# A change to a kernel

A Trainium2 kernel in raw Bass. Each change is traced through the code before it is run; then its result is given, and at the end why.

## The inputs

From the reference program:

~~~python
kernel_name = 'mk_prb_d1_jaxref_r8_3470d4'
~~~

The reference program's inputs, by name, type and shape:

~~~text
L0_attn_inputs: float32 [4, 1024, 128]
L0_attn_Wq: float32 [128, 128]
L0_attn_bq: float32 [128]
L0_attn_Wk: float32 [128, 128]
L0_attn_bk: float32 [128]
L0_attn_Wv: float32 [128, 128]
L0_attn_bv: float32 [128]
L0_attn_Wo: float32 [128, 128]
L0_attn_bo: float32 [128]
L0_ffn_w_gate: float32 [352, 128]
L0_ffn_w_up: float32 [352, 128]
L0_ffn_w_down: float32 [128, 352]
~~~

## The kernel

This version passes the check below. Parts that the changes do not touch are left out, as marked.

~~~python
from contextlib import ExitStack
import concourse.bass as bass
from concourse import mybir
F32 = mybir.dt.float32
BF16 = mybir.dt.bfloat16
I32 = mybir.dt.int32
ALU = mybir.AluOpType
ACT = mybir.ActivationFunctionType
AX = mybir.AxisListType
P = 128
B, S, E = 4, 1024, 128
H = 16
D = E // H
I = 352
NT = B * S // P
GT = 4
NG = B * S // (GT * P)
GW = GT * P
QUADS = H // 4
KT = S // P
HALF = S // 2
UNITS = 2 * KT
NU = B * QUADS * UNITS
BLK = 16
IC = [(0, 128), (128, 128), (256, I - 256)]
LN_EPS = 1e-5
LN_TILES = [slice(0, KT), slice(KT, NT)]
SCALE = float(D) ** -0.5
# ... lines 29 to 40 left out
assert len(K_PART) == C and ROW_END <= XROWS
W_GATE, W_UP, W_DOWN = 0, 3 * P, 6 * P
W_END = 6 * P + I
PW = 2 * P
JOB_0 = W_END + PW
PI = 2 * I
NP = NT // 2
QKV_IN = 16 * 6
W_IN = 16 * 7
X_LOADS = 4
PARTS_IN = 16 * 6
GATHERED = 16 * 4
BIAS_IN = 16 * 2
MAX_IN = 16 * 2
# ... lines 55 to 64 stand in the diff
    m, c = divmod(pos, 16)
    n, half = divmod(m, 2)
    x, g, qt = c % 2, c // 8, c // 2 % 4
    return m, n // QUADS, n % QUADS, half, x, g, qt
def unit_of(U):
# ... lines 70 to 96 stand in the diff
        act[key] = len(act)
    def to_dve(*key):
        dve[key] = len(dve)
    for g in range(2):
        for name in ("xnT", "q", "k", "v"):
            to_act(name, g)
    for pos in range(LEAD):
# ... lines 104 to 110 stand in the diff
            for j in (2 * i, 2 * i + 1):
# ... lines 112 to 120 stand in the diff
    with ExitStack() as ctx:
        def sb(name, shape, dt):
            return ctx.enter_context(nc.sbuf_tensor(name, shape, dt))
        def psum(name, shape, dt):
            return ctx.enter_context(nc.psum_tensor(name, shape, dt))
# ... lines 126 to 133 left out
        wq_s, wk_s, wv_s, wo_s = (sb(n, [P, P], F32) for n in ("wq_s", "wk_s", "wv_s", "wo_s"))
# ... lines 135 to 139 left out
        gT_s = sb("gT_s", [P, I], F32)
        uT_s = sb("uT_s", [P, I], F32)
        dT_s = sb("dT_s", [P, 3 * P], F32)
        x_s = sb("x_s", [P, NT * P], F32)
# ... lines 144 to 153 left out
        q_rows = nc.dram_tensor("q_rows", [P, C, B * S], BF16, kind="Internal").ap()
        k_rows = nc.dram_tensor("k_rows", [P, C, B * S], BF16, kind="Internal").ap()
# ... lines 156 to 167 left out
        ctxT_s = sb("ctxT_s", [P, GW], F32)
        o_s = [sb(f"o_s{i}", [P, GW], F32) for i in range(2)]
        xq = sb("xq", [P, PW], F32)
        xqT = sb("xqT", [P, PW], F32)
        tanh_s = sb("tanh_s", [P, PI], F32)
        gate_s = sb("gate_s", [P, PI], F32)
        hid = sb("hid", [P, PI], F32)
        hq = sb("hq", [P, 2, 3 * P], F32)
        hqT = [sb(f"hqT{i}", [P, 3 * P], F32) for i in range(2)]
# ... lines 177 to 195 left out
        bias_in = [sem(f"bias_in{i}") for i in range(QUADS)]
# ... lines 197 to 204 left out
        gathered = [sem(f"gathered{i}") for i in range(QUADS)]
# ... lines 206 to 209 left out
        st_free = sem("st_free")
        mx_full = sem("mx_full")
        mx_free = sem("mx_free")
# ... lines 213 to 231 left out
        def bank(*key):
            i = ST[key] % 3
            return low[:, 512 * i:512 * i + 512]
        def slot(*key):
            return mx[MX[key] % 2]
# ... lines 237 to 243 left out
        def _(sp):
            for i in range(2):
                sp.sem_inc(stored[i], 16)
# ... lines 247 to 254 left out
            for dst, src in ((wq_s, wq), (wk_s, wk), (wv_s, wv)):
                sp.dma_start(dst[:], src).then_inc(qkv_in, 16)
            for dst, src in ((bq_s, bq), (bk_s, bk), (bv_s, bv)):
                sp.dma_start(dst[:], src.rearrange("(p a) -> p a", a=1)).then_inc(qkv_in, 16)
            for g in range(2, NG):
                x_load(g)
            for base, w in ((W_GATE, wg), (W_UP, wu)):
                sp.dma_start(w_all[:, base:base + 2 * P].rearrange("p (c k) -> p c k", k=P),
                             w[0:2 * P, :].rearrange("(c p) k -> p c k", p=P)).then_inc(w_in, 16)
                sp.dma_start(w_all[0:IC[2][1], base + 2 * P:base + 3 * P], w[2 * P:I, :]).then_inc(w_in, 16)
            sp.dma_start(w_all[:, W_DOWN:W_DOWN + I], wd).then_inc(w_in, 16)
            sp.dma_start(wo_s[:], wo).then_inc(w_in, 16)
            sp.dma_start(bo_s[:], bo.rearrange("(a e) -> a e", a=1).to_broadcast([P, E])).then_inc(w_in, 16)
            def part_rows(part):
                return slice(*((0, 3), (3, 5), (5, 6))[part])
            def q_part(g, part):
                to = q_rows[:, part_rows(part), g * GW:(g + 1) * GW]
                sp.dma_start(to, qk_p[g % 2][0][:, part:part + 1, :].to_broadcast([P, to.shape[1], GW])).then_inc(
                    parts_out[g % 2], 16)
            def k_parts(g, part):
                to = k_rows[:, part_rows(part), g * GW:(g + 1) * GW]
                sp.dma_start(to, qk_p[g % 2][1][:, 0:to.shape[1], :]).then_inc(parts_out[g % 2], 16)
            def parts_to_dram(g):
                sp.wait_ge(two_parts_ok, g + 1)
# ... lines 279 to 282 left out
                sp.wait_ge(parts_ok, g + 1)
                q_part(g, 2)
                k_parts(g, 0)
            def gather(b, quad):
                r0, col = 32 * quad * C, b * S
                if b:
                    sp.wait_ge(st_free, ST["exp", ((b - 1) * QUADS + quad + 1) * UNITS - 1, 3] + 1)
                for i in range(2):
                    sp.wait_ge(parts_out[i], (b + 1) * PARTS_IN)
                for to, rows in ((q_op, q_flat), (k_op, k_flat)):
                    for x in range(2):
                        sp.dma_start(to[quad][XROWS * x:XROWS * x + HROWS, :, :],
                                     rows[r0:r0 + 4 * HROWS, col:col + S].rearrange(
                                         "(g x r) s -> x r g s", g=2, x=2)[x]).then_inc(gathered[quad], 16)
            def bias_rows_in(quad):
                for x in range(2):
                    sp.dma_start(k_op[quad][XROWS * x + ROW_BIAS:XROWS * x + ROW_MAX, :, :],
                                 bias_rows[4 * quad:4 * quad + 4].rearrange("(g x) c s -> x c g s", x=2)[x]).then_inc(
                                     bias_in[quad], 16)
            def max_rows(m):
                i, quad, half = m % 2, m // 2 % QUADS, m % 2
                sp.wait_ge(st_free, ST["turn", m] + 1)
                if m >= 2:
                    sp.wait_ge(m_in[i], m // 2 * MAX_IN)
                sp.dma_start(m_rows[i].rearrange("c x g t q -> (c x g t) q"), max_t[i][:]).then_inc(m_out[i], 16)
                sp.wait_ge(m_out[i], (m // 2 + 1) * 16)
                for part in range(2):
                    sp.dma_start(q_op[quad][ROW_MAX + part:P:XROWS, :, half * HALF:(half + 1) * HALF],
# ... lines 311 to 317 stand in the diff
            sp.dma_start(bias_rows, bias_p).then_inc(bias_out, 16)
            sp.wait_ge(ones_ok, 1)
            sp.wait_ge(bias_out, 16)
            for quad in range(QUADS):
                bias_rows_in(quad)
            for g in range(2):
                parts_to_dram(g)
# ... lines 325 to 343 stand in the diff
        @block.gpsimd
        def _(pool):
            steps = [0]
            def mark(ins):
                steps[0] += 1
                ins.then_inc(pool_step, 1)
            def settle():
                pool.wait_ge(pool_step, steps[0])
            def link(ins):
                mark(ins)
                settle()
            link(nc.gpsimd.memset(ident[:], 0.0))
            nc.gpsimd.affine_select(out=ident[:], in_=ident[:], compare_op=ALU.not_equal, fill=1.0, base=0,
                                    pattern=[[-1, P]], channel_multiplier=1).then_inc(ident_ok, 1)
            link(nc.gpsimd.memset(slope[:], 0.0))
            for h in range(H):
                link(nc.gpsimd.affine_select(out=slope[:], in_=slope[:], compare_op=ALU.not_equal, fill=SLOPES[h],
# ... lines 361 to 381 left out
            nc.gpsimd.tensor_scalar(bv_w[:], ident[:], 0.0, bv_s[:, 0:1], ALU.mult, ALU.add).then_inc(bv_ok, 1)
            def scale_to_grid(job):
                pool.wait_ge(inv_ok, job + 1)
                if job == 0:
                    n = W_END // BLK
                    mark(nc.gpsimd.tensor_tensor(blocks(zb[:, 0:W_END]), blocks(w_all[:]), spread(inv[:, 0:n]), ALU.mult))
                    mark(nc.gpsimd.tensor_tensor(blocks(zb[:, W_END:JOB_0]), blocks(pair_x(0)),
                                                 spread(inv[:, n:n + PW // BLK]), ALU.mult))
                else:
                    n = PI // BLK
                    mark(nc.gpsimd.tensor_tensor(blocks(zb[:, 0:PI]), blocks(hid[:]), spread(inv[:, 0:n]), ALU.mult))
                    if job < NP:
                        mark(nc.gpsimd.tensor_tensor(blocks(zb[:, PI:PI + PW]), blocks(pair_x(job)),
                                                     spread(inv[:, n:n + PW // BLK]), ALU.mult))
                settle()
                pool.sem_inc(z_ok, 1)
            def round_on_grid(job):
                w = job_cols(job)
                z, m = zb[:, 0:w], mb[:, 0:w]
                pool.wait_ge(pow_ok, job + 1)
                link(nc.gpsimd.tensor_scalar(m, m, 1.0, ROUND, ALU.max, ALU.mult))
                link(nc.gpsimd.tensor_tensor(z, z, m, ALU.add))
                link(nc.gpsimd.tensor_tensor(z, z, m, ALU.subtract))
                n = PI // BLK
                if job == 0:
                    n = W_END // BLK
                    mark(nc.gpsimd.tensor_tensor(blocks(w_all[:]), blocks(z[:, 0:W_END]), spread(sc[:, 0:n]), ALU.mult))
                    link(nc.gpsimd.tensor_tensor(blocks(xq[:]), blocks(z[:, W_END:JOB_0]),
                                                 spread(sc[:, n:n + PW // BLK]), ALU.mult))
                else:
                    if job >= 2:
                        pool.wait_ge(st_full, ST["hT", job - 2, 1] + 1)
                    mark(nc.gpsimd.tensor_tensor(
                        hq[:, :, 0:I].rearrange("p t (n k) -> p t n k", k=BLK),
                        z[:, 0:PI].rearrange("p (t n k) -> p t n k", t=2, k=BLK),
                        sc[:, 0:n].rearrange("p (t n) -> p t n", t=2).unsqueeze(3).to_broadcast([P, 2, n // 2, BLK]),
                        ALU.mult))
                    if job < NP:
                        pool.wait_ge(st_full, ST["xT", job - 1] + 1)
                        mark(nc.gpsimd.tensor_tensor(blocks(xq[:]), blocks(z[:, PI:PI + PW]),
                                                     spread(sc[:, n:n + PW // BLK]), ALU.mult))
                    settle()
                pool.sem_inc(quant_ok, 1)
            def add_bias(b):
                pool.wait_ge(bo_ok, 1)
                for i in range(2):
                    group = x_s[:, b * S + i * GW:b * S + (i + 1) * GW].rearrange("p (t e) -> p t e", e=E)
                    ins = nc.gpsimd.tensor_tensor(group, group, bo_s[:].unsqueeze(1).to_broadcast([P, GT, E]), ALU.add)
# ... lines 430 to 439 left out
            def three_parts(g, j, name):
                i = g % 2
                f, r, p = qk_f[i][j][:], qk_r[i][j][:], qk_p[i][j]
                pool.wait_ge(st_free, ST[name, g] + 1)
                if j == 0:
                    pool.wait_ge(parts_out[i], g // 2 * PARTS_IN)
                link(nc.gpsimd.tensor_copy(p[:, 0, :], f))
                link(nc.gpsimd.tensor_tensor(r, f, p[:, 0, :], ALU.subtract))
                link(nc.gpsimd.tensor_copy(p[:, 1, :], r))
                link(nc.gpsimd.tensor_tensor(p[:, 2, :], r, p[:, 1, :], ALU.subtract))
# ... lines 450 to 452 left out
            def swish(p):
                pool.wait_ge(st_free, ST["gate", p, 1] + 1)
                link(nc.gpsimd.tensor_scalar(tanh_s[:], tanh_s[:], 1.0, None, ALU.add))
                nc.gpsimd.tensor_tensor(gate_s[:], tanh_s[:], gate_s[:], ALU.mult).then_inc(swish_ok, 1)
            scale_to_grid(0)
            round_on_grid(0)
            link(nc.gpsimd.memset(v_op[1][:], 0.0))
            nc.gpsimd.memset(v_op[1][:, :, :, D:D + 1], 1.0).then_inc(v_zero_ok, 1)
            for U in range(NU):
# ... lines 462 to 481 stand in the diff
                act.wait_ge(var_ok, part + 1)
                ln_part = ln[:, :, LN_TILES[part]]
                nc.scalar.activation(ln_part[:, 1, :], ln_part[:, 0, :], ACT.Sqrt).then_inc(std_ok, 1)
            def full(*key):
                act.wait_ge(st_full, ST[key] + 1)
            def normalize(g):
                for t in range(GT):
                    ins = nc.scalar.activation(xn_s[0][:, (g * GT + t) * P:(g * GT + t + 1) * P],
                                               x_s[:, (g * GT + t) * P:(g * GT + t + 1) * P], ACT.Identity,
                                               scale=rstd[:, g * GT + t:g * GT + t + 1],
                                               bias=nmr[:, g * GT + t:g * GT + t + 1])
                ins.then_inc(xn_ok, 1)
            def keep_xnT(g):
                full("xnT", g)
                if g >= 2:
                    act.wait_ge(st_full, ST["v", g - 2] + 1)
                nc.scalar.copy(xnT_s[g % 2][:], bank("xnT", g)).then_inc(st_free, 1)
            def keep_q(g):
                full("q", g)
                if g >= 2:
                    act.wait_ge(parts_ok, g - 1)
                if g < 2:
                    nc.scalar.activation(qk_p[g][0][:, 0, :], bank("q", g), ACT.Identity, bias=bqs_s[:, 0:1], scale=SCALE)
                nc.scalar.activation(qk_f[g % 2][0][:], bank("q", g), ACT.Identity, bias=bqs_s[:, 0:1],
                                     scale=SCALE).then_inc(st_free, 1)
            def keep_k(g):
                full("k", g)
                if g < 2:
                    nc.scalar.activation(qk_p[g][1][:, 0, :], bank("k", g), ACT.Identity, bias=bk_s[:, 0:1])
                nc.scalar.activation(qk_f[g % 2][1][:], bank("k", g), ACT.Identity, bias=bk_s[:, 0:1]).then_inc(st_free, 1)
            def keep_v(g):
                b, i = g // 2, g % 2
                full("v", g)
                act.wait_ge(v_zero_ok, min(b, 1) + 1)
                if b >= 2:
                    act.wait_ge(pv_done, (b - 1) * QUADS * UNITS)
                nc.scalar.copy(v_op[b % 2][:, i * GT:(i + 1) * GT, :, 0:D].rearrange("p t h d -> p (t h) d"),
                               bank("v", g).rearrange("p (c d) -> p c d", d=D)).then_inc(st_free, 1)
            def exponential(U, j):
                if U < NU:
                    x, g = HEAD[j]
                    full("exp", U, j)
                    nc.scalar.activation(probs[U % 3][:, 2 * g + x, :], bank("exp", U, j), ACT.Exp).then_inc(st_free, 1)
            def keep_turn(m):
                full("turn", m)
# ... lines 527 to 532 stand in the diff
            act.wait_ge(bqs_ok, 1)
            act.wait_ge(ln_ok, 1)
            normalize(0)
            keep_xnT(0)
            normalize(1)
            keep_q(0)
            keep_k(0)
            keep_v(0)
            keep_xnT(1)
            keep_q(1)
            keep_k(1)
            keep_v(1)
# ... lines 545 to 551 stand in the diff
                    exponential(U, j)
                    if j == 0 and U % KT == 1 and U > KT:
                        m = U // KT - 1
                        act.wait_ge(pv_done, U - 1)
# ... lines 556 to 603 stand in the diff
            def mark(ins):
                count[0] += 1
                ins.then_inc(dve_step, 1)
            def settle():
                dve.wait_ge(dve_step, count[0])
            def link(ins):
                mark(ins)
                settle()
            def full(*key):
                dve.wait_ge(mx_full, MX[key] + 1)
            def norm_stats(part):
                tiles = LN_TILES[part]
                for load in range(tiles.start * X_LOADS // NT, tiles.stop * X_LOADS // NT):
                    dve.wait_ge(x_in[load], 16 * NG // X_LOADS)
                    for t in range(load * NT // X_LOADS, (load + 1) * NT // X_LOADS):
                        mark(nc.vector.bn_stats(stats[:, t, :], x_s[:, t * P:(t + 1) * P]))
# ... lines 620 to 623 left out
                nc.vector.tensor_scalar(ln[:, 0, tiles], mv[:, tiles, 1], LN_EPS, None, ALU.add).then_inc(var_ok, 1)
            def norm_scale(part):
# ... lines 626 to 635 left out
                nc.vector.tensor_scalar(nmr[:, tiles], w1, -1.0, None, ALU.mult).then_inc(ln_ok, 1)
# ... lines 637 to 643 left out
            def two_parts(g):
                for j, name in ((0, "q"), (1, "k")):
                    dve.wait_ge(st_free, ST[name, g] + 1)
# ... lines 647 to 649 left out
            def block_maxima(job):
                if job == 0:
                    dve.wait_ge(w_in, W_IN)
                    dve.wait_ge(pad_ok, 2)
                    n = W_END // BLK
                    mark(nc.vector.tensor_reduce(am[:, 0:n], blocks(w_all[:]), AX.X, ALU.max, apply_absolute_value=True))
                    dve.wait_ge(xn_ok, 1)
                    mark(nc.vector.tensor_reduce(am[:, n:n + PW // BLK], blocks(pair_x(0)), AX.X, ALU.max,
                                                 apply_absolute_value=True))
                else:
                    n = PI // BLK
                    mark(nc.vector.tensor_reduce(am[:, 0:n], blocks(hid[:]), AX.X, ALU.max, apply_absolute_value=True))
                    if job < NP:
                        dve.wait_ge(xn_ok, job // 4 * 2 + job % 4 // 2 + 1)
                        mark(nc.vector.tensor_reduce(am[:, n:n + PW // BLK], blocks(pair_x(job)), AX.X, ALU.max,
                                                     apply_absolute_value=True))
# ... lines 666 to 682 left out
            def reduce_chunk(pos):
                m, b, quad, half, x, g, qt = chunk(pos)
                to = neg_max[m % 2][:, 8 * x + 4 * g + qt:8 * x + 4 * g + qt + 1]
                full("max", pos)
                nc.vector.tensor_reduce(to, slot("max", pos)[:], AX.X, ALU.max, negate=True).then_inc(mx_free, 1)
                if pos % 16 == 15:
                    dve.wait_ge(mx_free, MX["max", pos] + 1)
                    if m >= 2:
                        dve.wait_ge(st_full, ST["turn", m - 2] + 1)
                    link(nc.vector.tensor_copy(neg_parts[m % 2][:, 0:16], neg_max[m % 2][:]))
                    nc.vector.tensor_tensor(neg_parts[m % 2][:, 16:32], neg_max[m % 2][:], neg_parts[m % 2][:, 0:16],
                                            ALU.subtract).then_inc(parts_max_ok, 1)
# ... lines 695 to 712 stand in the diff
                    heads = slot("pvT", p)[:, 0:512].rearrange("p (t h c) -> p t h c", h=4, c=32)
                    if b >= 2 and quad == 0 and half == 0:
                        dve.wait_ge(st_full, ST["ctxT", 2 * b - 3] + 1)
                    link(nc.vector.reciprocal(pv_r[:].rearrange("p (t h) -> p t h", h=4), heads[:, :, :, D]))
                    nc.vector.tensor_tensor(
                        ctx_s[b % 2][:, 4 * half:4 * half + 4, 32 * quad:32 * quad + 32].rearrange(
                            "p t (h d) -> p t h d", d=D), heads[:, :, :, 0:D],
# ... lines 720 to 730 stand in the diff
                    dve.sem_inc(mx_free, 1)
                    dve.sem_inc(bo_ok, 1)
            mark(nc.vector.memset(v_op[0][:], 0.0))
            norm_stats(0)
            norm_scale(0)
            settle()
# ... lines 737 to 743 left out
            norm_scale(1)
            block_maxima(0)
            block_scales(0)
            block_inverses(0)
            for pos in range(LEAD):
# ... lines 749 to 755 stand in the diff
                        job_on_vector(job)
# ... lines 757 to 768 stand in the diff
                if ST[key] >= 3:
                    pe.wait_ge(st_free, ST[key] - 2)
            def free_slot(*key):
                if MX[key] >= 2:
                    pe.wait_ge(mx_free, MX[key] - 1)
            def project(name, g):
                i = g % 2
                free_bank(name, g)
                if name == "xnT":
                    pe.wait_ge(xn_ok, g + 1)
                    for t in range(GT):
                        c = (i * GT + t) * P
                        ins = nc.tensor.transpose(bank("xnT", g)[:, t * P:(t + 1) * P], xn_s[g // 2 % 2][:, c:c + P], ident[:])
                    ins.then_inc(st_full, 1)
                    return
                pe.wait_ge(st_free, ST["xnT", g] + 1)
# ... lines 785 to 792 left out
            def half_chunk(pos, kh):
                m, b, quad, half, x, g, qt = chunk(pos)
# ... lines 795 to 797 left out
                if pos % 32 == 0 and kh == 0:
                    pe.wait_ge(bias_in[quad], BIAS_IN)
                    pe.wait_ge(gathered[quad], (b + 1) * GATHERED)
# ... lines 801 to 803 left out
                if kh == 1:
                    ins.then_inc(mx_full, 1)
            def turn(m):
# ... lines 807 to 809 left out
                nc.tensor.transpose(bank("turn", m)[0:32, 0:64].bitcast(BF16), neg_parts[m % 2][:],
                                    ident_b[:]).then_inc(st_full, 1)
            def score(U, j):
                b, quad, half, kt = unit_of(U)
# ... lines 814 to 819 left out
                nc.tensor.matmul(bank("exp", U, j), k_op[quad][r, g, kt * P:(kt + 1) * P],
                                 q_op[quad][r, g, half * HALF:(half + 1) * HALF], start=True, stop=True).then_inc(st_full, 1)
            def value_product(U):
                b, quad, half, kt = unit_of(U)
                if kt == 0 and U:
                    pe.wait_ge(pv_kept, U // KT)
                if U % (QUADS * UNITS) == 0:
                    pe.wait_ge(st_free, ST["v", 2 * b + 1] + 1)
                pe.wait_ge(st_free, ST["exp", U, 3] + 1)
                for hh in range(4):
                    ins = nc.tensor.matmul(pv[32 * hh:32 * hh + 32, :], v_op[b % 2][:, kt, 4 * quad + hh, :],
                                           probs[U % 3][:, hh, :], start=(kt == 0), stop=(kt == KT - 1),
                                           tile_position=(0, 32 * hh))
                ins.then_inc(pv_done, 1)
            def job_on_array(job):
                kind, p = job[0], job[1] if len(job) > 1 else 0
                if kind == "xT":
                    free_bank("xT", p)
                    pe.wait_ge(quant_ok, p + 1)
                    for t in range(2):
                        ins = nc.tensor.transpose(bank("xT", p)[:, t * P:(t + 1) * P], xq[:, t * P:(t + 1) * P], ident[:])
                    ins.then_inc(st_full, 1)
                elif kind == "gate":
                    t = job[2]
                    free_bank("gate", p, t)
                    pe.wait_ge(st_free, max(ST["xT", p], ST["gT",]) + 1)
# ... lines 846 to 857 stand in the diff
                    pe.wait_ge(quant_ok, p + 2)
                    for c in range(3):
                        ins = nc.tensor.transpose(bank("hT", p, t)[:, c * P:(c + 1) * P], hq[:, t, c * P:(c + 1) * P],
# ... lines 861 to 872 stand in the diff
                elif kind == "turn":
                    turn(p)
                elif kind == "pvT":
                    free_slot("pvT", p)
                    pe.wait_ge(pv_kept, p + 1)
                    for t in range(4):
                        ins = nc.tensor.transpose(slot("pvT", p)[:, t * P:(t + 1) * P], pv_s[:, t * P:(t + 1) * P], ident[:])
                    ins.then_inc(mx_full, 1)
                elif kind == "ctxT":
                    free_bank("ctxT", p)
                    pe.wait_ge(mx_free, MX["pvT", p // 2 * 8 + 6 + p % 2] + 1)
                    for t in range(4):
                        ins = nc.tensor.transpose(bank("ctxT", p)[:, t * P:(t + 1) * P],
# ... lines 886 to 895 stand in the diff
                    free_slot("bvo")
                    pe.wait_ge(bv_ok, 1)
                    pe.wait_ge(w_in, W_IN)
                    nc.tensor.matmul(slot("bvo")[:, 0:P], bv_w[:], wo_s[:], start=True, stop=True).then_inc(mx_full, 1)
                elif kind in ("gT", "uT"):
                    free_bank(kind)
                    pe.wait_ge(quant_ok, 1)
                    base = W_GATE if kind == "gT" else W_UP
                    for c, (i0, n) in enumerate(IC):
                        ins = nc.tensor.transpose(bank(kind)[:, i0:i0 + n], w_all[0:n, base + c * P:base + (c + 1) * P],
                                                  ident[0:n, 0:n])
                    ins.then_inc(st_full, 1)
                elif kind == "dT":
                    free_bank("dT")
                    pe.wait_ge(quant_ok, 1)
                    for c, (i0, n) in enumerate(IC):
                        ins = nc.tensor.transpose(bank("dT")[0:n, c * P:(c + 1) * P],
# ... lines 913 to 915 left out
            project("xnT", 0)
# ... lines 917 to 920 left out
            for name in ("xnT", "q", "k", "v"):
                project(name, 1)
            for pos in range(LEAD):
                for kh in range(2):
# ... lines 925 to 931 stand in the diff
                        if pos < CHUNKS:
# ... lines 933 to 939 stand in the diff
                for job in end(U):
                    job_on_array(job)
_INS = ["L0_attn_inputs", "L0_attn_Wq", "L0_attn_bq", "L0_attn_Wk", "L0_attn_bk", "L0_attn_Wv", "L0_attn_bv",
        "L0_attn_Wo", "L0_attn_bo", "L0_ffn_w_gate", "L0_ffn_w_up", "L0_ffn_w_down"]
_OUTS = [((B, S, E), "float32")]
def kernel(**inputs):
# ... lines 946 to 951 left out
    for name in _INS:
        a = _np.ascontiguousarray(inputs[name])
        arrays[f"in_{name}_dram"] = a
        args.append(nc.dram_tensor(f"in_{name}_dram", a.shape, _mybir.dt.from_np(a.dtype), kind="ExternalInput").ap())
    for i, (shape, dtype) in enumerate(_OUTS):
        dt = _mybir.dt.from_np(_np.dtype(dtype))
        args.append(nc.dram_tensor(f"out_{i}_dram", shape, dt, kind="ExternalOutput").ap())
# ... lines 959 to 961 left out
~~~

## The check

Each version is built for the chip and then run in the instruction-level simulator with its race detector on. The run must end, and the outputs must be finite and agree with the reference within bounds. A version can fail by a data race, a semaphore race, a deadlock, NaN or inf, wrong values, a read of memory that it has not written, or a refusal by the build. The simulator fills memory that was never written with NaN and refuses most reads of bytes that still belong to an earlier tile. The race detector takes semaphore waits and drains, with what follows from them, as order. Queue order serves between TensorE's matmuls and transposes, except in the row-tile case below; on another engine it does not order a compute instruction's write after an earlier compute instruction's read, whatever the distance. It also counts as data races, when nothing orders them, two engines on one PSUM bank and 32-partition quadrant, reads included; two matmuls from different row tiles of one tiling mode into one bank and quadrant; and two Pool instructions in which different Q7 cores both read or both write the same 16 partitions, the cores being counted from each operand's start partition. A wait on an engine's compute instruction covers its earlier compute instructions. Most reads of SBUF or PSUM bytes last written under another tensor's name are refused, padding included.

## Change 1, to the kernel above

~~~diff
--- before.py
+++ after.py
@@ -55,10 +55,9 @@
 LEAD = 23
 CHUNKS = 2 * B * QUADS * UNITS
 HALVES = 2 * B * QUADS
-def ffn_unit(p):
-    return 10 + 15 * p
-def group_unit(g):
-    return 19 + 60 * (g // 2 - 1) + 15 * (g % 2)
+FFN_FIRST, FFN_STEP = 4, 15
+MIDDLE = ("gate", "q", "k", "v", "gT", "uT", "dT", "bvo")
+IN_DVE_RING = ("up", "down", "pvT", "wo", "bvo")
 def turn_unit(m):
     return (16 * m + 15 - LEAD) // 2 + 1
 def chunk(pos):
@@ -70,27 +69,57 @@
     n, u = divmod(U, UNITS)
     return n // QUADS, n % QUADS, u // KT, u % KT
 HEAD = ((1, 0), (1, 1), (0, 0), (0, 1))
-def extras(U):
-    out = []
-    p, f = divmod(U - ffn_unit(0), ffn_unit(1) - ffn_unit(0))
-    if 0 <= p < NP:
-        out += {0: [("xT", p)], 1: [("gate", p, 0)], 2: [("gate", p, 1)], 5: [("up", p)], 12: [("hT", p, 0)],
-                13: [("hT", p, 1)], 14: [("down", p)]}.get(f, [])
-    for g in range(2, NG):
-        out += {0: [("xnT", g)], 1: [("q", g)], 2: [("k", g)], 9: [("v", g)]}.get(U - group_unit(g), [])
-    out += [("turn", m) for m in range(LEAD // 16, HALVES) if turn_unit(m) == U]
-    m, f = U // KT - 1, U % KT
-    if m >= 0:
-        out += [("pvT", m)] * (f == 2)
-        if m // 2 % QUADS == QUADS - 1:
-            out += {4: [("ctxT", m // 8 * 2 + m % 2)], 5: [("wo", m // 8 * 2 + m % 2)]}.get(f, [])
-    out += {0: [("bvo",)], 7: [("gT",)], 8: [("uT",)], 9: [("dT",)]}.get(U, [])
-    return out
-IN_DVE_RING = ("up", "down", "pvT", "wo", "bvo")
+def norm_unit(b):
+    return 1 if b == 1 else 60 * b - 59
+def parts_unit(g):
+    return 60 * (g // 2 - 1) + 16 + 15 * (g % 2)
+def plan():
+    at, busy = {}, set()
+    def put(first, *job):
+        place = job[0] in MIDDLE
+        while (first, place) in busy:
+            first += 1
+        busy.add((first, place))
+        at[job] = first
+        return first
+    for U, job in enumerate(("bvo", "gT", "uT", "dT")):
+        put(U, job)
+    for m in range(HALVES):
+        if m >= LEAD // 16:
+            put(turn_unit(m), "turn", m)
+        put(KT * (m + 1) + 2, "pvT", m)
+    x_at = put(FFN_FIRST, "xT", 0)
+    for p in range(NP):
+        U = put(x_at + 1, "gate", p, 0)
+        U = put(U + 1, "gate", p, 1)
+        U = put(U + 2, "up", p, 0)
+        up = put(U + 1, "up", p, 1)
+        if p + 1 < NP:
+            x_at = put(max(FFN_FIRST + FFN_STEP * (p + 1), up + 7), "xT", p + 1)
+        U = put(up + 7, "hT", p, 0)
+        U = put(U + 1, "hT", p, 1)
+        U = put(U + 1, "down", p, 0)
+        put(U + 1, "down", p, 1)
+    for b in range(1, B):
+        for g in (2 * b, 2 * b + 1):
+            U = norm_unit(b) + 1 + 8 * (g % 2)
+            for name in ("xnT", "q", "k"):
+                U = put(U + 1, name, g)
+            assert U < parts_unit(g)
+            put(max(U, QUADS * UNITS * (b - 1) + 2) + 1, "v", g)
+    for hb in range(2 * B):
+        U = put(at["pvT", hb // 2 * 8 + 6 + hb % 2] + 1, "ctxT", hb)
+        for i in range(2):
+            U = put(max(U, at["down", 2 * hb + 1, 1]) + 1, "wo", hb, i)
+    return at
+AT = plan()
+JOBS = {}
+for _job, _unit in AT.items():
+    JOBS.setdefault(_unit, []).append(_job)
 def middle(U):
-    return [job for job in extras(U) if job[0] in IN_DVE_RING]
+    return [job for job in JOBS.get(U, ()) if job[0] in MIDDLE]
 def end(U):
-    return [job for job in extras(U) if job[0] not in IN_DVE_RING]
+    return [job for job in JOBS.get(U, ()) if job[0] not in MIDDLE]
 def rings():
     act, dve = {}, {}
     def to_act(*key):
@@ -104,7 +133,9 @@
         to_dve("max", pos)
         if pos == 17:
             to_act("turn", 0)
-    for U in range(NU + KT):
+    def to_ring(job):
+        (to_dve if job[0] in IN_DVE_RING else to_act)(*job)
+    for U in range(NU + 2 * KT):
         for i in range(2):
             if LEAD + 2 * U + i < CHUNKS:
                 to_dve("max", LEAD + 2 * U + i)
@@ -112,9 +143,9 @@
                 if U < NU:
                     to_act("exp", U, j)
             for job in middle(U) if i == 0 else ():
-                to_dve(*job)
+                to_ring(job)
         for job in end(U):
-            to_act(*job)
+            to_ring(job)
     return act, dve
 ST, MX = rings()
 def attn_ffn(nc, x, wq, bq, wk, bk, wv, bv, wo, bo, wg, wu, wd, out):
@@ -311,7 +342,7 @@
                                  m_rows[i][part].rearrange("x g t q -> x g (t q)")).then_inc(m_in[i], 16)
             def store(hb):
                 g, i = hb, hb % 2
-                sp.wait_ge(mx_free, MX["wo", hb] + 1)
+                sp.wait_ge(mx_free, MX["wo", hb, 1] + 1)
                 sp.dma_start(out_tok[g * GT:(g + 1) * GT].rearrange("t p e -> p t e"),
                              o_s[i].rearrange("p (t e) -> p t e", e=E)).then_inc(stored[i], 16)
             sp.wait_ge(bias_ok, 1)
@@ -325,19 +356,19 @@
             for quad in range(QUADS):
                 gather(0, quad)
             max_rows(0)
-            for U in range(NU + KT):
-                for m in range(LEAD // 16, HALVES):
-                    if turn_unit(m) + 1 == U:
-                        max_rows(m)
+            for U in range(NU + 2 * KT):
+                for job in end(U - 1):
+                    if job[0] == "turn":
+                        max_rows(job[1])
                 for g in range(2, NG):
-                    if group_unit(g) + 8 == U:
+                    if parts_unit(g) + 4 == U:
                         parts_to_dram(g)
                 for b in range(1, B):
                     for quad in range(QUADS):
-                        if max(group_unit(2 * b + 1) + 9, (b - 1) * QUADS * UNITS + (quad + 1) * UNITS + 1) == U:
+                        if max(parts_unit(2 * b + 1) + 5, (b - 1) * QUADS * UNITS + (quad + 1) * UNITS + 1) == U:
                             gather(b, quad)
-                for job in extras(U - 1):
-                    if job[0] == "wo":
+                for job in end(U - 1):
+                    if job[0] == "wo" and job[2] == 1:
                         store(job[1])
             for i in range(2):
                 sp.wait_ge(stored[i], 16 + 16 * NG // 2)
@@ -462,20 +493,19 @@
                 b, u = divmod(U, QUADS * UNITS)
                 if u == 2:
                     add_bias(b)
+                for p in range(NP):
+                    if U == AT["gate", p, 1] + 1:
+                        swish(p)
+                    if U == AT["up", p, 1] + 1:
+                        scale_to_grid(p + 1)
+                    if U == AT["up", p, 1] + 3:
+                        round_on_grid(p + 1)
                 for g in range(2, NG):
-                    if U == group_unit(g) - 2:
+                    if U == norm_unit(g // 2):
                         normalize(g)
-                    if U == group_unit(g) + 4:
+                    if U == parts_unit(g):
                         three_parts(g, 0, "q")
-                    if U == group_unit(g) + 4:
                         three_parts(g, 1, "k")
-                for p in range(NP):
-                    if U == ffn_unit(p) + 3:
-                        swish(p)
-                    if U == ffn_unit(p) + 6:
-                        scale_to_grid(p + 1)
-                    if U == ffn_unit(p) + 8:
-                        round_on_grid(p + 1)
         @block.scalar
         def _(act):
             def std(part):
@@ -527,6 +557,48 @@
                 if m >= 2:
                     act.wait_ge(m_out[m % 2], m // 2 * 16)
                 nc.scalar.copy(max_t[m % 2][:], bank("turn", m)[0:32, 0:64].bitcast(BF16)).then_inc(st_free, 1)
+            def job_on_scalar(job):
+                kind, p = job[0], job[1] if len(job) > 1 else 0
+                if kind == "xT":
+                    full("xT", p)
+                    if p:
+                        act.wait_ge(mx_full, MX["up", p - 1, 1] + 1)
+                    nc.scalar.copy(xqT[:], bank("xT", p)[:, 0:PW]).then_inc(st_free, 1)
+                elif kind == "gate":
+                    t = job[2]
+                    full("gate", p, t)
+                    if p:
+                        act.wait_ge(mx_free, MX["up", p - 1, 1] + 1)
+                    nc.scalar.activation(tanh_s[:, t * I:(t + 1) * I], bank("gate", p, t)[:, 0:I], ACT.Tanh, scale=0.5)
+                    nc.scalar.copy(gate_s[:, t * I:(t + 1) * I], bank("gate", p, t)[:, 0:I]).then_inc(st_free, 1)
+                elif kind == "hT":
+                    t = job[2]
+                    full("hT", p, t)
+                    if p:
+                        act.wait_ge(mx_full, MX["down", p - 1, t] + 1)
+                    nc.scalar.copy(hqT[t][:], bank("hT", p, t)[:, 0:3 * P]).then_inc(st_free, 1)
+                elif kind == "xnT":
+                    keep_xnT(p)
+                elif kind == "q":
+                    keep_q(p)
+                elif kind == "k":
+                    keep_k(p)
+                elif kind == "v":
+                    keep_v(p)
+                elif kind == "turn":
+                    keep_turn(p)
+                elif kind == "ctxT":
+                    full("ctxT", p)
+                    if p:
+                        act.wait_ge(mx_full, MX["wo", p - 1, 1] + 1)
+                    nc.scalar.copy(ctxT_s[:], bank("ctxT", p)).then_inc(st_free, 1)
+                elif kind in ("gT", "uT"):
+                    full(kind)
+                    nc.scalar.copy((gT_s if kind == "gT" else uT_s)[:], bank(kind)[:, 0:I]).then_inc(st_free, 1)
+                elif kind == "dT":
+                    full("dT")
+                    nc.scalar.copy(dT_s[:, 0:2 * P], bank("dT")[:, 0:2 * P])
+                    nc.scalar.copy(dT_s[0:96, 2 * P:3 * P], bank("dT")[0:96, 2 * P:3 * P]).then_inc(st_free, 1)
             std(0)
             act.wait_ge(qkv_in, QKV_IN)
             nc.scalar.mul(bqs_s[:], bq_s[:], SCALE).then_inc(bqs_ok, 1)
@@ -545,7 +617,7 @@
             std(1)
             nc.scalar.activation(exp_warm[:], bqs_s[:], ACT.Exp)
             keep_turn(0)
-            for U in range(NU + KT):
+            for U in range(NU + 2 * KT):
                 if 3 <= U < NU:
                     act.wait_ge(pv_done, U - 2)
                 for j in range(4):
@@ -556,48 +628,10 @@
                         if m:
                             act.wait_ge(mx_full, MX["pvT", m - 1] + 1)
                         nc.scalar.copy(pv_s[:], pv).then_inc(pv_kept, 1)
+                    for job in middle(U) if j == 1 else ():
+                        job_on_scalar(job)
                 for job in end(U):
-                    kind, p = job[0], job[1] if len(job) > 1 else 0
-                    if kind == "xT":
-                        full("xT", p)
-                        if p:
-                            act.wait_ge(mx_full, MX["up", p - 1] + 1)
-                        nc.scalar.copy(xqT[:], bank("xT", p)[:, 0:PW]).then_inc(st_free, 1)
-                    elif kind == "gate":
-                        t = job[2]
-                        full("gate", p, t)
-                        if p:
-                            act.wait_ge(mx_free, MX["up", p - 1] + 1)
-                        nc.scalar.activation(tanh_s[:, t * I:(t + 1) * I], bank("gate", p, t)[:, 0:I], ACT.Tanh, scale=0.5)
-                        nc.scalar.copy(gate_s[:, t * I:(t + 1) * I], bank("gate", p, t)[:, 0:I]).then_inc(st_free, 1)
-                    elif kind == "hT":
-                        t = job[2]
-                        full("hT", p, t)
-                        if p:
-                            act.wait_ge(mx_full, MX["down", p - 1] + 1)
-                        nc.scalar.copy(hqT[t][:], bank("hT", p, t)[:, 0:3 * P]).then_inc(st_free, 1)
-                    elif kind == "xnT":
-                        keep_xnT(p)
-                    elif kind == "q":
-                        keep_q(p)
-                    elif kind == "k":
-                        keep_k(p)
-                    elif kind == "v":
-                        keep_v(p)
-                    elif kind == "turn":
-                        keep_turn(p)
-                    elif kind == "ctxT":
-                        full("ctxT", p)
-                        if p:
-                            act.wait_ge(mx_full, MX["wo", p - 1] + 1)
-                        nc.scalar.copy(ctxT_s[:], bank("ctxT", p)).then_inc(st_free, 1)
-                    elif kind in ("gT", "uT"):
-                        full(kind)
-                        nc.scalar.copy((gT_s if kind == "gT" else uT_s)[:], bank(kind)[:, 0:I]).then_inc(st_free, 1)
-                    elif kind == "dT":
-                        full("dT")
-                        nc.scalar.copy(dT_s[:, 0:2 * P], bank("dT")[:, 0:2 * P])
-                        nc.scalar.copy(dT_s[0:96, 2 * P:3 * P], bank("dT")[0:96, 2 * P:3 * P]).then_inc(st_free, 1)
+                    job_on_scalar(job)
         @block.vector
         def _(dve):
             count = [0]
@@ -695,18 +729,21 @@
             def job_on_vector(job):
                 kind, p = job[0], job[1] if len(job) > 1 else 0
                 if kind == "up":
-                    full("up", p)
+                    t = job[2]
+                    full("up", p, t)
                     dve.wait_ge(swish_ok, p + 1)
                     dve.wait_ge(z_ok, p + 1)
-                    link(nc.vector.scalar_tensor_tensor(
-                        hid.rearrange("p (t c) -> p t c", c=I), gate_s.rearrange("p (t c) -> p t c", c=I), 0.5,
-                        slot("up", p)[:].rearrange("p (t c) -> p t c", c=512)[:, :, 0:I], ALU.mult, ALU.mult))
+                    half = slice(t * I, (t + 1) * I)
+                    mark(nc.vector.scalar_tensor_tensor(hid[:, half], gate_s[:, half], 0.5, slot("up", p, t)[:, 0:I],
+                                                        ALU.mult, ALU.mult))
+                    settle()
                     dve.sem_inc(mx_free, 1)
                 elif kind == "down":
-                    full("down", p)
+                    t = job[2]
+                    full("down", p, t)
                     dve.wait_ge(xb_ok, p // 4 + 1)
-                    to = x_s[:, p * PW:(p + 1) * PW]
-                    nc.vector.tensor_tensor(to, slot("down", p)[:, 0:PW], to, ALU.add).then_inc(mx_free, 1)
+                    to = x_s[:, p * PW + t * P:p * PW + (t + 1) * P]
+                    nc.vector.tensor_tensor(to, slot("down", p, t)[:, 0:P], to, ALU.add).then_inc(mx_free, 1)
                 elif kind == "pvT":
                     b, quad, half = p // 8, p // 2 % QUADS, p % 2
                     full("pvT", p)
@@ -720,11 +757,12 @@
                         pv_r[:].rearrange("p (t h) -> p t h", h=4).unsqueeze(3).to_broadcast([P, 4, 4, D]),
                         ALU.mult).then_inc(mx_free, 1)
                 elif kind == "wo":
-                    full("wo", p)
+                    i = job[2]
+                    full("wo", p, i)
                     dve.wait_ge(stored[p % 2], (p // 2 + 1) * 16)
-                    dve.wait_ge(mx_free, MX["down", 2 * p + 1] + 1)
-                    nc.vector.tensor_tensor(o_s[p % 2][:], slot("wo", p)[:, 0:512], x_s[:, p * GW:(p + 1) * GW],
-                                            ALU.add).then_inc(mx_free, 1)
+                    dve.wait_ge(mx_free, MX["down", 2 * p + 1, 1] + 1)
+                    nc.vector.tensor_tensor(o_s[p % 2][:, i * PW:(i + 1) * PW], slot("wo", p, i)[:, 0:PW],
+                                            x_s[:, p * GW + i * PW:p * GW + (i + 1) * PW], ALU.add).then_inc(mx_free, 1)
                 elif kind == "bvo":
                     full("bvo")
                     link(nc.vector.tensor_tensor(bo_s[:], slot("bvo")[:, 0:P], bo_s[:], ALU.add))
@@ -749,7 +787,7 @@
                 if pos == 8:
                     powers(0)
                 reduce_chunk(pos)
-            for U in range(NU + KT):
+            for U in range(NU + 2 * KT):
                 for i in range(2):
                     pos = LEAD + 2 * U + i
                     for job in middle(U) if i == 1 else ():
@@ -757,12 +795,14 @@
                     if pos < CHUNKS:
                         reduce_chunk(pos)
                     for p in range(NP):
-                        if U == ffn_unit(p) + 5 and i == 1:
-                            block_maxima(p + 1)
-                        if U == ffn_unit(p) + 6:
+                        if U == AT["up", p, 1] + 1:
                             (block_scales if i == 0 else block_inverses)(p + 1)
-                        if U == ffn_unit(p) + 8 and i == 0:
+                        if U == AT["up", p, 1] + 3 and i == 0:
                             powers(p + 1)
+                for job in end(U):
+                    job_on_vector(job)
+                    if job[0] == "up" and job[2] == 1:
+                        block_maxima(job[1] + 1)
         @block.tensor
         def _(pe):
             def free_bank(*key):
@@ -846,12 +886,11 @@
                     nc.tensor.matmul(bank("gate", p, t)[:, 0:I], xqT[:, t * P:(t + 1) * P], gT_s[:],
                                      start=True, stop=True).then_inc(st_full, 1)
                 elif kind == "up":
-                    free_slot("up", p)
+                    t = job[2]
+                    free_slot("up", p, t)
                     pe.wait_ge(st_free, max(ST["xT", p], ST["uT",]) + 1)
-                    for t in range(2):
-                        ins = nc.tensor.matmul(slot("up", p)[:, 512 * t:512 * t + I], xqT[:, t * P:(t + 1) * P], uT_s[:],
-                                               start=True, stop=True)
-                    ins.then_inc(mx_full, 1)
+                    nc.tensor.matmul(slot("up", p, t)[:, 0:I], xqT[:, t * P:(t + 1) * P], uT_s[:],
+                                     start=True, stop=True).then_inc(mx_full, 1)
                 elif kind == "hT":
                     t = job[2]
                     free_bank("hT", p, t)
@@ -861,12 +900,12 @@
                                                   ident[:])
                     ins.then_inc(st_full, 1)
                 elif kind == "down":
-                    free_slot("down", p)
-                    pe.wait_ge(st_free, max(ST["hT", p, 1], ST["dT",]) + 1)
-                    for t in range(2):
-                        for c, (_, n) in enumerate(IC):
-                            ins = nc.tensor.matmul(slot("down", p)[:, t * P:(t + 1) * P], hqT[t][0:n, c * P:(c + 1) * P],
-                                                   dT_s[0:n, c * P:(c + 1) * P], start=(c == 0), stop=(c == 2))
+                    t = job[2]
+                    free_slot("down", p, t)
+                    pe.wait_ge(st_free, max(ST["hT", p, t], ST["dT",]) + 1)
+                    for c, (_, n) in enumerate(IC):
+                        ins = nc.tensor.matmul(slot("down", p, t)[:, 0:P], hqT[t][0:n, c * P:(c + 1) * P],
+                                               dT_s[0:n, c * P:(c + 1) * P], start=(c == 0), stop=(c == 2))
                     ins.then_inc(mx_full, 1)
                 elif kind in ("xnT", "q", "k", "v"):
                     project(kind, p)
@@ -886,10 +925,12 @@
                                                   ctx_s[p // 2 % 2][:, 4 * (p % 2) + t, :], ident[:])
                     ins.then_inc(st_full, 1)
                 elif kind == "wo":
-                    free_slot("wo", p)
+                    i = job[2]
+                    free_slot("wo", p, i)
                     pe.wait_ge(st_free, ST["ctxT", p] + 1)
-                    for t in range(4):
-                        ins = nc.tensor.matmul(slot("wo", p)[:, t * P:(t + 1) * P], ctxT_s[:, t * P:(t + 1) * P], wo_s[:],
+                    for t in range(2):
+                        c = (2 * i + t) * P
+                        ins = nc.tensor.matmul(slot("wo", p, i)[:, t * P:(t + 1) * P], ctxT_s[:, c:c + P], wo_s[:],
                                                start=True, stop=True)
                     ins.then_inc(mx_full, 1)
                 elif kind == "bvo":
@@ -925,7 +966,7 @@
                     half_chunk(pos, kh)
                 if pos == 17:
                     turn(0)
-            for U in range(NU + KT):
+            for U in range(NU + 2 * KT):
                 for i in range(2):
                     pos = LEAD + 2 * U + i
                     for kh in range(2):
@@ -933,7 +974,7 @@
                             half_chunk(pos, kh)
                         if U < NU:
                             score(U, 2 * i + kh)
-                    if 0 < U <= NU and i == (0 if middle(U) else 1):
+                    if 0 < U <= NU and i == 1:
                         value_product(U - 1)
                     for job in middle(U) if i == 0 else ():
                         job_on_array(job)
~~~

### Trace

**Step 1, the diff in order.**
- Constants: `ffn_unit`/`group_unit` go. `FFN_FIRST`, `FFN_STEP` and `MIDDLE` arrive, and `IN_DVE_RING` moves up.
- `extras` becomes `plan()`/`AT`/`JOBS`, with at most one middle and one end job per unit.
- `rings`: a middle job may enter either ring, and so may an end job. Range becomes `NU + 2 * KT` = 272.
- SP: `store` waits on `wo,hb,1`. `parts_to_dram` and `gather` move.
- Pool: `swish`, scale, round, `normalize` and `three_parts` move.
- Scalar: `job_on_scalar`, with middle jobs after j=1.
- Vector: `up`, `down` and `wo` split in two. `block_maxima` follows `up,p,1`.
- PE: split matmuls. `value_product` always runs at i=1.

**Step 2, do the rings match the engines?** `rings` gives, per unit: exp 0, 1, middle, exp 2, 3, end in ST; max(i=0), middle (only `bvo` is in both tuples), max(i=1), end in MX. Scalar runs `middle(U) if j == 1` after `exponential(U, 1)`. PE runs middle jobs after both kh of i=0. Vector runs middle jobs at i=1 before `reduce_chunk`. `job_on_scalar` skips `up`, and `job_on_vector` skips `gate`. All three orders agree.

**Step 3, the plan by hand.** Turns sit at 8m-3 and pvT at 8m+10; these never collide.
- p=0: xT 4, gate 5 and 6, up 8 and 9, xT1 19, hT 16 and 17. Down starts at 18 (pvT), 19 (xT1), so 20; the second finds turn 21 and takes 22.
- p=3: xT 49, gate 50 and 51, up 54 and 55, xT4 64, hT 62 and 63, down 65 and 67.
- p=15: xT near 229, up near 233, down near 247.
- The last ctxT is at 259 and wo at 260, 261; its store is at SP unit 262, below 272.
- Pool's loop stops at 256; its last round is near 237. Every job is reached.

**Step 4, could ctxT(hb) precede wo(hb-1,1)?** Scalar waits `MX["wo", p - 1, 1] + 1`, so this would deadlock. ctxT0 is 59 and wo(0,0) 60. wo(0,1) scans from 61: turn, hT, hT, xT4, down, pvT, down, up(4,0) at 68, turn 69, up(4,1) at 70; it lands on 71. ctxT1 scans from 67 and lands on 72, then wo 73 and 75. A delayed wo leaves every earlier unit in its scan full, so ctxT cannot slip ahead of it. The down term does not push wo past the next ctxT: down(5,1) is near 97 against ctxT3 at 131.

**Step 5, q/k/v placement.** Batch 1: dT holds 3, so xnT2 is 4; gates hold 5 and 6, so q2 is 7, k2 8, v2 9. Group 3: 11, 12, 13, 14. Batch 2: xnT4 63, q 64, k 67, v 68; then 71 to 74. Batch 3: xnT6 123, q 124, k 127, v 131; then 132 to 135. The assert compares 8<16, 13<31, 67<76, 73<91, 127<136, 134<151, and all hold. keep_q(4) needs `parts_ok` 3, from Pool unit 16. keep_v(4) needs `pv_done` 64, reached at PE unit 64. keep_v(6) needs 128, reached at 128, before 131.

**Step 6, does early `normalize` make a semaphore race on `xn_ok`?** Scalar gives the first two increments and Pool the next two, now at Pool unit 1. Pool first passes `wait_ge(inv_ok, 1)`, which Vector reaches after `norm_scale(1)`. That needs the root from Scalar's `std(1)`, queued after `normalize(1)`; the exact wait in `norm_scale` is left out, but the root is its operand. Pool's increments therefore follow both Scalar ones.

**Step 7, xn_s reuse.** Units 61 and 121 overwrite batches 0 and 1. The last reader of pair 3 is `scale_to_grid(3)` at up(2,1)+1 = 41, and of pair 7 about 101. Pool has settled those, and `inv_ok` covers Vector's maxima. The xnT transposes of those batches are at units below 15, and Pool's later `st_full` waits for xT cover them. The body of Pool's `normalize` is left out; no printed line contradicts its inputs.

**Step 8, x_s.** `add_bias(b)` at 64b+2 follows `normalize` at 1, 61, 121. Down(4,0) is 81 against bias at 66; `xb_ok` guards it. The split down writes `p*PW + t*P`, disjoint halves. wo waits for `MX["down", 2p+1, 1]`, which covers both halves and the earlier pair.

**Step 9, split up.** Slot reads are `[:, 0:I]` in one bank; one PSUM input, SBUF output, both legal. `hid` is rewritten after `z_ok` p+1, when Pool has read it. Each half marks, settles and then does `sem_inc(mx_free)`, so no earlier reduction's increment is outstanding. `block_maxima(p+1)` comes after both settles. Gate(p+1) waits for up(p,1), which covers `gate_s` half 0 too.

**Step 10, buffers behind split matmuls.** xqT: xT(p) waits `mx_full` up(p-1,1), and gate matmuls are earlier on PE. hqT[t]: waits down(p-1,t); down(p,t) waits hT(p,t). hq: round(2) at 27 waits hT(0,1), placed at 17. xq: round waits xT(job-1). The `first_mm` chain of three per down is contiguous. wo puts two finished 128-column products in one bank, so clearing bits loses nothing.

**Step 11, `value_product` at i=1.** Unit 9 Scalar copies pv after `pv_done` 8, done at PE unit 8. PE unit 9 then runs product 8, which waits `pv_kept` 1. Product U-3 runs at PE unit U-2, before Scalar's `pv_done` U-2. At 257 the copy needs 256, done at 256. No cycle arises.

**Step 12, Pool against SP.** Pool U=7 swish precedes Vector's up at 8; scale is at 10 and round at 12, with powers(1) on Vector at 12. three_parts(2) is at 16, SP sends at 20, group 3 at 31 and 35, gather(1) at 36. PE needs gathered at pos 128, which is U=52. Quad 1 needs exp 31, done before 36. max_rows(3) follows at SP 22, for scores at 24. gT at PE unit 1 waits `quant_ok` 1, whose Pool work needs only Vector's prologue.

**Step 13, o_s.** Both wo halves wait stored 16, 32 and so on. Store waits for half 1. Final count 16+64 = 80 matches.

**Step 14, forecast.** No fault is found on the printed lines. The riskiest new access is Pool's early `normalize` into xn_s at 61 and 121; the settled `scale_to_grid(3)` and `(7)`, after `inv_ok`, close it. The remaining doubt is the left-out body of `normalize`. A pass is expected.

Verdict before the run: it passes the check (chance of passing: 83 in 100).

### Result

The version deadlocked.

~~~text
DeadlockException: Deadlock detected!
simulate(): machine quiescent with 5 timeline(s) still parked — deadlock:
  Core 0: ACT is stuck at I-3996 (EventSemaphore, just before kernel.py:630): pv_done (Sem142) is 256 and must be >= 264. Everything found on this core that adds to it has run; PE I-12093 (Matmult, kernel.py:870) is the last in program order.
  Core 0: PE is stuck at I-12131 (EventSemaphore, just after kernel.py:933): barrier_Pool_Activation_PE_DVE_SP_release (Sem97) is 0 and must be >= 1. PL I-12138 (EventSemaphore) would add 4, but comes 1 instruction after I-12137, where PL is stuck.
  Core 0: DVE is stuck at I-12133 (EventSemaphore, just after kernel.py:764): barrier_Pool_Activation_PE_DVE_SP_release (Sem97) is 0 and must be >= 1. PL I-12138 (EventSemaphore) would add 4, but comes 1 instruction after I-12137, where PL is stuck.
  Core 0: SP is stuck at I-12135 (EventSemaphore): barrier_Pool_Activation_PE_DVE_SP_release (Sem97) is 0 and must be >= 1. PL I-12138 (EventSemaphore) would add 4, but comes 1 instruction after I-12137, where PL is stuck.
  Core 0: PL is stuck at I-12137 (EventSemaphore): barrier_Pool_Activation_PE_DVE_SP_gather (Sem96) is 3 and must be >= 4. ACT I-12128 (Drain, just after kernel.py:630) would add 1, but comes 3 instructions after I-3996, where ACT is stuck.
~~~

## Trying a fix

ACT is the culprit: `pv_done` stands at 256 and ACT asks for 264. PE, DVE and SP stand in the closing barrier's release, and PL waits for ACT's gather increment. `NU` is 4 * 4 * 16 = 256, and each of the 256 value products adds one, so 256 is final. Scalar's copy guard, `U % KT == 1 and U > KT`, has no upper bound. Under the old range `NU + KT` the last match was U = 257, m = 31, which asks for 256. The change's `for U in range(NU + 2 * KT):` also admits U = 265, m = 32, which asks for `U - 1` = 264. Step 11 stopped at 257. The copy needs an upper bound. The longer range must stay, since ctxT and wo reach past unit 257. The other printed unit-driven work is bounded by `NU`, `CHUNKS` or the plan, or by equality with a fixed unit, as SP's `parts_to_dram` and `gather` are.

~~~diff
--- before.py
+++ after.py
@@ -623,5 +623,5 @@
                 for j in range(4):
                     exponential(U, j)
-                    if j == 0 and U % KT == 1 and U > KT:
+                    if j == 0 and U % KT == 1 and KT < U < NU + KT:
                         m = U // KT - 1
                         act.wait_ge(pv_done, U - 1)
~~~

The bound `NU + KT` = 264 keeps U = 9 to 257, all 32 copies, and drops only U = 265, whose copy no pvT job reads. ACT then reaches its drain and the barrier releases. The other engines had already finished their programs, so another deadlock is unlikely. The patch adds no access or count. What remains is mainly a wrong value that the stall hid, for instance around the left-out body of `normalize`. Chance of passing: 88 in 100.

The patched version passed the check.

The run confirms that the bounded guard removes the deadlock and that no race or wrong value was hidden behind it; the patched version was not run on a chip. The patch cures the fault and gives up no overlap. The try's "The longer range must stay" is false: the last planned wo is at 261 and its store at SP unit 262, so Scalar's old `range(NU + KT)`, ending at 263, would also do.

## Why change 1 failed

The rule is plain arithmetic of the code: a wait above the total of all increments never passes. Before the change only the end of Scalar's loop, at unit 263, kept the open condition from matching once too often. The Trainium skill's page on debugging hangs lists an unsatisfiable semaphore wait as a cause of hangs, so a chip would hang too (not run).

The trace in hindsight. Step 11 ended with "At 257 the copy needs 256, done at 256. No cycle arises." That is true of unit 257, but the step left out the match at unit 265. It took the last match under the old range for the last under the new one. Step 1 had already written down `NU + 2 * KT` = 272, and the condition and its wait are unchanged lines, shown in full by the diff and the kernel text.

Looking for a cycle was also not enough, because a wait can be impossible with no cycle at all.

Step 3 used the 272 only to show that "Every job is reached", and did not ask which old conditions the added trips would meet. Step 14's "No fault is found on the printed lines" is false, because the match at unit 265 stands on them. The last ctxT at 259 and wo at 260 and 261 stand.

Other placements in the trace are false, though they did not cause the deadlock. Step 5 treated `xnT` as a middle job, but `MIDDLE` does not hold it, so it competes with the end jobs. By `plan`, xnT2 is 3, q2 4, k2 7 and v2 8. Batch 2 has xnT4 71, q4 72, k4 73, v4 74, then 72, 75, 76 and 77. Batch 3 has xnT6 123, q6 124, k6 125, v6 131, then 135 to 138. The assert still holds, as 7<16, 13<31, 73<76, 76<91, 125<136 and 137<151.

In step 4, xnT4 and xnT5 hold 71 and 72, so wo(0,1) is 73, ctxT1 75, and wo(1,0) and wo(1,1) are 76 and 87; ctxT3 is 139, not 131. The order it argued for still holds. In step 3, the last pair has xT 238, up 244 and 246, and down 255 and 256, so Pool's last round is at 249, still below 256.

To carry over. When a change lengthens a loop, evaluate every condition in its body on the added trips, and compare each wait reached there with the total number of increments.
